# Relative-position attention with a top-2 routed eight-expert MLP

A Trainium2 kernel in raw Bass, and a series of changes to it. Each change is traced through the code, then its result is given.

The kernel runs three phases, `project`, `attend` and `mix`; `attend` walks 512 units, one per head of a batch entry and block of 128 query rows, as a software pipeline with peeled steps, a `Fori` loop of two heads per trip and a tail. For each unit TensorE forms scores, VectorE adds the skewed relative term and takes the row maximum, and ScalarE applies the exponential. TensorE then transposes the probabilities in four groups through the two PSUM banks of `t_ps`. ScalarE copies groups 0, 2 and 3 into `pt_full`, from which VectorE writes a high plane and GpSimd the low remainder, while VectorE splits group 1 straight from PSUM; TensorE multiplies both planes with the split value rows. The hand-overs of these groups are ordered by counting semaphores whose targets grow by a fixed count per unit.

## The inputs

The reference program's inputs, by name, type and shape:

~~~text
L0_attn_x: float32 [2, 2048, 256]
L0_attn_Wq: float32 [256, 256]
L0_attn_bq: float32 [256]
L0_attn_Wk: float32 [256, 256]
L0_attn_bk: float32 [256]
L0_attn_Wv: float32 [256, 256]
L0_attn_bv: float32 [256]
L0_attn_Wo: float32 [256, 256]
L0_attn_bo: float32 [256]
L0_attn_relative_k: float32 [511, 16]
L0_attn_relative_v: float32 [511, 16]
L0_ffn_router_w: float32 [8, 256]
L0_ffn_gate_w: float32 [8, 256, 512]
L0_ffn_gate_b: float32 [8, 512]
L0_ffn_up_w: float32 [8, 256, 512]
L0_ffn_up_b: float32 [8, 512]
L0_ffn_down_w: float32 [8, 512, 256]
L0_ffn_down_b: float32 [8, 256]
~~~

## The kernel

This version passes the check below. Parts that the changes do not touch are left out, as marked.

~~~python
import math
from contextlib import ExitStack
import concourse.bass as bass
from concourse import mybir
FP32 = mybir.dt.float32
BF16 = mybir.dt.bfloat16
FP16 = mybir.dt.float16
ALU = mybir.AluOpType
ACT = mybir.ActivationFunctionType
AX = mybir.AxisListType
P = 128
B, L, D, H, DK = 2, 2048, 256, 16, 16
MAXLEN = 256
TOK = B * L
BH = B * H
NB = L // P
KD = D // P
CH = 512
NCH = TOK // CH
TPC = CH // P
NE, F = 8, 512
FT = F // P
EPS = 1e-5
PARTS = 6 * DK
Q_PLANES = (0, 0, 1, 1, 0, 2)
K_PLANES = (0, 1, 0, 1, 2, 0)
M_LO, M_HI = -6, 2
WIN = (M_HI - M_LO + 1) * P
RELW = WIN + P
# ... lines 30 to 35 left out
def rel_groups(c):
    return -(-(blocks(c) + 1) // 4)
GROUPS_BH = sum(rel_groups(c) for c in range(NB))
GROUPS_BEFORE = [sum(rel_groups(i) for i in range(c)) for c in range(NB)]
STEP = 2 * NB
UNITS = BH * NB
HALF_C = NB // 2
SHIFTS = P // DK
SHIFT_GROUPS = P // SHIFTS
REL_BLOCKS = M_HI - M_LO + 1
TGROUPS = NB // 4
EDGE = 2 * MAXLEN - 1
LEFT0, LEFT_N = M_LO * P - (P - 1), P + SHIFTS
MAIN0, MAIN_N = -2 * P - (P - 1), 2 * P + P - 1 + 2 * P + 1
TABLE_N = LEFT_N + MAIN_N
TABLE_ROWS = 10 * P
# ... lines 52 to 58 left out
LAG_SKEW, LAG_S, LAG_E, LAG_T, LAG_PV = 2, 3, 4, 5, 6
LAG_RV = LAG_PV + HALF_C - 1
LAG_SEL = LAG_RV + HALF_C
LAG_O = LAG_SEL + 4
PEEL = LAG_O + 1
PROB_SCALE_LN = 12 * math.log(2.0)
WEIGHTS = ("gate_w", "up_w", "down_w")
W_SCALE = 16.0
TOPK = 2
GROUP = 256
HALVES = GROUP // P
NT = TOK // P
GROUPS = TOK * TOPK // GROUP + NE - 1
SLOTS = GROUPS * GROUP
CLEAR, CLEAR_P = SLOTS // NCH, 96
CAP = TOK // GROUP
PAD_T, PAD_E = NT // 2, NE // 2
assert SLOTS % NCH == 0 and CLEAR % CLEAR_P == 0
def rel_group_index(it, k):
    return it * (2 * GROUPS_BH) + (k // NB) * GROUPS_BH + GROUPS_BEFORE[k % NB]
ACT_GROUPS = (0, 2, 3)
DVE_GROUP = 1
def bank_items(k):
    scores = [("scores", k - LAG_S, bank) for bank in range(L // CH)] if k >= LAG_S else []
    return scores + [("rel", k, n) for n in range(rel_groups(k % NB))]
BANKS = 3
BANK_ITEMS = [item for k in range(PEEL + 2 * STEP + LAG_O) for item in bank_items(k)]
ITEM_INDEX = {item: i for i, item in enumerate(BANK_ITEMS)}
assert (ITEM_INDEX[("rel", PEEL + STEP, 0)] - ITEM_INDEX[("rel", PEEL, 0)]) % BANKS == 0
def kind_of(c, blk):
    return 1 if blk < c + M_LO else 2 if blk > c + M_HI else 0
def pieces(c, g):
    out = []
    for blk in range(4 * g, 4 * g + 4):
        near = kind_of(c, blk) == 0
        if out and out[-1][2] == near:
            out[-1][1] = blk + 1
        else:
            out.append([blk, blk + 1, near])
    return out
def half_range(half, d):
# ... lines 100 to 111 left out
def project(nc, hbm, keep):
    with ExitStack() as ctx:
        def sb(name, shape, dt=FP32):
            return ctx.enter_context(nc.sbuf_tensor(name, shape, dt))
        def sem(name):
            return ctx.enter_context(nc.semaphore(name))
        FULL = ((0, 0), (0, 1), (1, 0), (1, 1))
        NFULL = len(FULL)
# ... lines 120 to 145 left out
        psum = [ctx.enter_context(nc.psum_tensor(f"pa{i}", [P, CH], FP32)) for i in range(8)]
# ... lines 147 to 189 left out
        def _(sp):
# ... lines 191 to 250 left out
            sp.nop(nofuse=True)
            sp.wait_ge(s_rkd, 16 * len(K_PLANES))
            sp.nop(nofuse=True)
            sp.wait_ge(s_tbr, 64)
# ... lines 255 to 263 left out
        @block.gpsimd
        def _(pool):
            ident, pick, shift_mask = keep["ident"], keep["pick"], keep["shift_mask"]
            nc.gpsimd.memset(blank[:, :], 0.0).then_inc(s_bl, 1)
            nc.gpsimd.memset(ident[:, :], 0.0).then_inc(s_pre, 1)
            nc.gpsimd.memset(pick[:, :], 0.0).then_inc(s_pre, 1)
            nc.gpsimd.memset(shift_mask[:, :], 1.0).then_inc(s_pre, 1)
            pool.wait_ge(s_pre, 3)
            nc.gpsimd.affine_select(out=ident[:, :], in_=ident[:, :], compare_op=ALU.not_equal,
                                    fill=1.0, base=0, pattern=[[-1, P]], channel_multiplier=1).then_inc(s_id, 1)
            for j in range(SHIFTS):
                if j:
                    pool.wait_ge(s_id, j + 1)
                nc.gpsimd.affine_select(out=pick[:, :], in_=pick[:, :], compare_op=ALU.not_equal, fill=1.0,
                                        base=-DK * j, pattern=[[-1, DK]], channel_multiplier=1).then_inc(s_id, 1)
            nc.gpsimd.affine_select(out=shift_mask[:, :], in_=shift_mask[:, :], compare_op=ALU.is_ge, fill=0.0,
                                    base=-DK * (SHIFTS - 1), pattern=[[DK, SHIFTS]], channel_multiplier=1).then_inc(s_id, 1)
            pool.wait_ge(s_id, SHIFTS + 2)
            nc.gpsimd.affine_select(out=shift_mask[:, :], in_=shift_mask[:, :], compare_op=ALU.is_ge, fill=0.0,
                                    base=DK * SHIFTS - 1, pattern=[[-DK, SHIFTS]], channel_multiplier=-1).then_inc(s_id, 1)
            def step(gg, par, first, last):
                g = gg * 2 + par
                for v in range(NFULL):
                    pool.wait_ge(s_mid, g * NFULL + v + 1)
                    pool.nop(nofuse=True)
                    nc.gpsimd.tensor_tensor(planes[:, v, 2, :], rest[:, v, :], planes[:, v, 1, :],
                                            ALU.subtract).then_inc(s_pl, 1)
            chunks(pool, step)
        @block.scalar
# ... lines 293 to 300 left out
            def step(gg, par, first, last):
                g = gg * 2 + par
                if not (last and par):
                    deviations(*((gg, 1) if par == 0 else (gg + 1, 0)))
                def middle(v):
                    act.wait_ge(s_fr, g * NFULL + v + 1)
                    nc.scalar.copy(planes[:, v, 1, :], rest[:, v, :]).then_inc(s_mid, 1)
                for v, (kind, half) in enumerate(FULL):
                    act.wait_ge(s_qk, g * NFULL + v + 1)
                    if not (first and par == 0):
                        act.wait_ge(s_fr, (g - 1) * NFULL + v + 1)
                    bias, scale = (bq, 1.0) if kind == 0 else (kbias, DK ** -0.5)
                    nc.scalar.activation(full[:, v, :], qk_ps[half][:, :], ACT.Identity,
                                         bias=bias[:, half:half + 1], scale=scale).then_inc(s_f, 1)
                    if v >= 1:
                        middle(v - 1)
                middle(NFULL - 1)
            chunks(act, step)
        @block.vector
        def _(dve):
# ... lines 321 to 340 left out
            def relative_values():
                nc.vector.tensor_copy(table_parts[:, 0, :], table[:, :]).then_inc(s_tb, 1)
                dve.wait_ge(s_tb, 1)
                nc.vector.tensor_tensor(table_parts[:, 1, :], table[:, :], table_parts[:, 0, :],
                                        ALU.subtract).then_inc(s_tb, 1)
            relative_values()
            def relative_keys():
                dve.wait_ge(s_rk, 16)
                nc.vector.tensor_copy(rk_parts[:, 0, :], rk[:, :]).then_inc(s_rkp, 1)
                dve.wait_ge(s_rkp, 1)
                nc.vector.tensor_tensor(rk_rest[:, :], rk[:, :], rk_parts[:, 0, :], ALU.subtract).then_inc(s_rkp, 1)
                dve.wait_ge(s_rkp, 2)
                nc.vector.tensor_copy(rk_parts[:, 1, :], rk_rest[:, :]).then_inc(s_rkp, 1)
                dve.wait_ge(s_rkp, 3)
                nc.vector.tensor_tensor(rk_parts[:, 2, :], rk_rest[:, :], rk_parts[:, 1, :],
                                        ALU.subtract).then_inc(s_rkp, 1)
            def step(gg, par, first, last):
                g = gg * 2 + par
                dve.wait_ge(s_xt, g + 1)
                for k in range(KD):
                    ins = nc.vector.tensor_copy(xc[par][:, k, :], xt_ps[k][:, :])
                ins.then_inc(s_xc, 1)
                if not (last and par):
                    if not (first and par == 0):
                        dve.wait_ge(s_xw[1 - par], (gg + par) * 16)
                    normalise(*((gg, 1) if par == 0 else (gg + 1, 0)))
                for v in range(NFULL):
                    i = g * NFULL + v
                    dve.wait_ge(s_f, i + 1)
                    if not (first and par == 0):
                        dve.wait_ge(s_plw[v], g * 16)
                    nc.vector.tensor_copy(planes[:, v, 0, :], full[:, v, :]).then_inc(s_hi, 1)
                    dve.wait_ge(s_hi, i + 1)
                    nc.vector.tensor_tensor(rest[:, v, :], full[:, v, :], planes[:, v, 0, :],
                                            ALU.subtract).then_inc(s_fr, 1)
                for t in range(TPC):
                    if t % 2 == 0:
                        dve.wait_ge(s_v, g * 3 + t // 2 + 1)
                    ins = nc.vector.tensor_tensor(
                        v_all[:, :, g * TPC + t, :],
                        v_ps[t // 2][:, (t % 2) * D:(t % 2 + 1) * D].rearrange("p (h d) -> p h d", h=H),
                        bv[:, :].rearrange("p (h d) -> p h d", h=H), ALU.add)
                    if t % 2:
                        ins.then_inc(s_ve, 1)
                dve.wait_ge(s_v, g * 3 + 3)
                nc.vector.tensor_copy(keep["logits"][:, bass.ds(g * TPC, TPC), :],
                                      r_ps[:, 0:TPC * NE].rearrange("p (t e) -> p t e", t=TPC)).then_inc(s_ve, 1)
                if first and par:
                    relative_keys()
# ... lines 390 to 394 left out
            def step(gg, par, first, last):
                g = gg * 2 + par
                start = first and par == 0
                pe.wait_ge(s_xn, g + 1)
                if not start:
                    pe.wait_ge(s_xc, g)
                for k in range(KD):
                    for t in range(TPC):
                        ins = nc.tensor.transpose(xt_ps[k][:, t * P:(t + 1) * P],
                                                  xn[:, par, t, k * P:(k + 1) * P], keep["ident"][:, :])
                ins.then_inc(s_xt, 1)
                pe.wait_ge(s_xc, g + 1)
                for v, (kind, half) in enumerate(FULL):
                    if not (start and v < 2):
                        pe.wait_ge(s_f, g * NFULL + v - 1)
                    for k in range(KD):
                        ins = nc.tensor.matmul(qk_ps[half][:, :], (wq, wk)[kind][:, k, half * P:(half + 1) * P],
                                               xc[par][:, k, :], start=(k == 0), stop=(k == KD - 1))
                    ins.then_inc(s_qk, 1)
                for t in range(TPC):
                    if t % 2 == 0 and not start:
                        pe.wait_ge(s_ve, (g - 1) * 3 + t // 2 + 1)
                    for k in range(KD):
                        ins = nc.tensor.matmul(v_ps[t // 2][:, (t % 2) * D:(t % 2 + 1) * D],
                                               xc[par][:, k, t * P:(t + 1) * P], wv[:, k, :],
                                               start=(k == 0), stop=(k == KD - 1))
                    if t % 2:
                        ins.then_inc(s_v, 1)
                if not start:
                    pe.wait_ge(s_ve, g * 3)
                for t in range(TPC):
                    for k in range(KD):
                        ins = nc.tensor.matmul(r_ps[:, t * NE:(t + 1) * NE], xc[par][:, k, t * P:(t + 1) * P],
                                               wr[:, k, :], start=(k == 0), stop=(k == KD - 1))
                ins.then_inc(s_v, 1)
            chunks(pe, step)
def attend(nc, hbm, keep):
    with ExitStack() as ctx:
        def sb(name, shape, dt=FP32):
            return ctx.enter_context(nc.sbuf_tensor(name, shape, dt))
        def sem(name):
            return ctx.enter_context(nc.semaphore(name))
        VERSIONS = 3
        VW = 3 * DK
        RING_SUMS = 2 * NB
        V_STAGES = [(0, part) for part in range(4)] + [(v, part) for v in (1, 2) for part in range(-1, 4)]
# ... lines 441 to 461 left out
        psum = [ctx.enter_context(nc.psum_tensor(f"pb{i}", [P, CH], FP32)) for i in range(8)]
        score_ps, t_ps, o_ps, s_ps, r_ps = psum[:BANKS], psum[3:5], psum[5], psum[6], psum[7]
        s_stk = [sem(f"b_stacks{i}") for i in range(2)]
        s_vi = [sem(f"b_v_in{i}") for i in range(2)]
        s_vp = sem("b_v_parts")
        s_g = sem("b_rel_product")
        s_ge = sem("b_rel_on_chip")
        s_gw = [sem(f"b_rel_stored{i}") for i in range(2)]
        s_gr = [sem(f"b_skewed{i}") for i in range(2)]
        s_s = sem("b_scores")
        s_add = sem("b_scores_added")
        s_nm = sem("b_neg_max")
        s_rm = sem("b_raw_max")
        s_exp = sem("b_exp")
        s_t = sem("b_transposed")
        s_ea = sem("b_t_evac_act")
        s_hi = sem("b_high")
        s_lo = sem("b_low")
        s_hd = sem("b_high_dve")
        s_pv = sem("b_pt_used")
        s_or = sem("b_out_read")
        s_rl = sem("b_rel_values")
        s_rle = sem("b_rel_values_on_chip")
        s_sel = sem("b_rel_values_picked")
        s_o1 = sem("b_out_steps")
        s_o = sem("b_out")
        s_ow = [sem(f"b_out_stored{i}") for i in range(2)]
        block = ctx.enter_context(nc.Block())
        HALF_STEP = STEP // HALF_C
        def skew_src(slot, width):
            return bass.AP(hbm["rel_scratch"].tensor, slot * P * RELW + P - 1, [[RELW - 1, P], [1, width]])
        def pipeline(eng, step):
            for k in range(PEEL):
                step(0, k)
            with eng.Fori(0, UNITS // STEP - 2) as it:
                for k in range(PEEL, PEEL + STEP):
                    step(it, k)
            for k in range(PEEL, 2 * STEP + LAG_O + HALF_C):
                step(UNITS // STEP - 2, k)
        def exists(it, k):
            return k >= 0 and (not isinstance(it, int) or STEP * it + k < UNITS)
        def half_at(k, lag):
            return (k - lag) // HALF_C, (k - lag) % HALF_C
# ... lines 505 to 511 left out
        def wait_bank(it, kind, k, n):
# ... lines 513 to 515 left out
            if i >= 0:
# ... lines 517 to 519 left out
                else:
                    nc.tensor.wait_ge(s_ge, rel_group_index(it, u) + m + 1)
        def load_stacks(sp, it, head, planes=range(6)):
            b = head % 2
            for s in planes:
                rows = bass.ds((it + head // 2) * DK, DK)
                sp.dma_start(q_stack[b][DK * s:DK * (s + 1), :],
                             hbm["planes"][0, Q_PLANES[s], rows, b * L:(b + 1) * L]).then_inc(s_stk[b], 16)
                sp.dma_start(k_stack[b][DK * s:DK * (s + 1), :],
                             hbm["planes"][1, K_PLANES[s], rows, b * L:(b + 1) * L]).then_inc(s_stk[b], 16)
        def load_v(sp, it, head):
            b = head % 2
            src = hbm["v_rows"][bass.ds(it + head // 2, 1), :, b * NB:(b + 1) * NB, :]
            sp.dma_start(v_in[b][:, :, :], src.rearrange("o p n d -> p (o n) d")).then_inc(s_vi[b], 16)
        STK = 12 * 16
        def near_block(half, part, c, d, a, z):
            return pt_near[half][:, part, c % HALF_C, d - M_LO, a:z]
        def pt_piece(c, part, a, z, near):
            if near:
                rows = pt_near[c // HALF_C][:, part, c % HALF_C, :, :].rearrange("p n l -> p (n l)")
                return rows[:, (a - c - M_LO) * P:(z - c - M_LO) * P]
            g = a // 4
            if g < 3:
                rows = pt_near[0][:, part, g, :, :].rearrange("p n l -> p (n l)")
            else:
                rows = pt_far[:, part, :]
            return rows[:, (a - 4 * g) * P:(z - 4 * g) * P]
        @block.sync
        def _(sp):
            load_stacks(sp, 0, 0)
            load_v(sp, 0, 0)
            def step(it, k):
                u = k
                if exists(it, u):
                    c = u % NB
                    for n in range(rel_groups(c)):
                        sp.wait_ge(s_ge, rel_group_index(it, u) + n + 1)
                        sp.nop(nofuse=True)
                        if n == 0 and u >= 2:
                            sp.wait_ge(s_gr[u % 2], uses(it, u - 2, 2, 16))
                            sp.nop(nofuse=True)
                        w = min(CH, (blocks(c) + 1) * P - n * CH)
                        sp.dma_start(hbm["rel_scratch"][u % 2, :, n * CH:n * CH + w],
                                     rel[n][:, 0:w]).then_inc(s_gw[u % 2], 16)
                u = k - 1
                if exists(it, u):
                    sp.wait_ge(s_gw[u % 2], stored(it, u))
                    sp.nop(nofuse=True)
                    if u >= 2:
                        sp.wait_ge(s_add, it * (4 * STEP) + 4 * (u - 1))
                        sp.nop(nofuse=True)
                    w = blocks(u % NB) * P
                    sp.dma_start(skewed[u % 2][:, 0:w], skew_src(u % 2, w)).then_inc(s_gr[u % 2], 16)
                if 4 <= k % NB < 10 and exists(it, (k // NB + 1) * NB):
                    head = k // NB + 1
                    if head >= 2 and k % NB == 4:
                        sp.wait_ge(s_s, it * (4 * STEP) + 4 * NB * (head - 1))
                        sp.nop(nofuse=True)
                    load_stacks(sp, it, head, [k % NB - 4])
                    if k % NB == 4:
                        if head >= 2:
                            sp.wait_ge(s_vp, it * (2 * len(V_STAGES)) + (head - 1) * len(V_STAGES))
                            sp.nop(nofuse=True)
                        load_v(sp, it, head)
                h, i = half_at(k, LAG_O)
                if i == HALF_C - 1 and h >= 0 and exists(it, h * HALF_C):
                    sp.wait_ge(s_o, it * HALF_STEP + h + 1)
                    sp.nop(nofuse=True)
                    b, n0 = (h // 2) % 2, ((h // 2) % 2) * NB + (h % 2) * HALF_C
                    dst = hbm["attn"][bass.ds(it + h // 4, 1), :, n0:n0 + HALF_C, :]
                    sp.dma_start(dst.rearrange("o p n d -> p (o n) d"), out[h % 2][:, :, :]).then_inc(s_ow[h % 2], 16)
# ... lines 591 to 595 left out
        def _(pool):
            def v_part(it, head, stage):
                b = head % 2
                version, part = V_STAGES[stage]
                n = it * (2 * len(V_STAGES)) + head * len(V_STAGES)
                if stage == 0:
                    pool.wait_ge(s_vi[b], it * 16 + (head // 2 + 1) * 16)
                    if head >= 2:
                        pool.wait_ge(s_pv, it * (4 * STEP) + 4 * NB * (head - 1))
                    pool.nop(nofuse=True)
                else:
                    pool.wait_ge(s_vp, n + stage)
                    pool.nop(nofuse=True)
                parts = v_head[b][:, version, :, :, :]
                full = v_full if version else v_in[b]
                if part == -1:
                    end = keep[("rv_lo", "rv_hi")[version - 1]][:, :].rearrange("p (o d) -> p o d", o=1)
                    ins = nc.gpsimd.tensor_tensor(v_full[:, :, :], v_in[b][:, :, :], end.to_broadcast([P, NB, DK]), ALU.add)
                if part == 0:
                    ins = nc.gpsimd.tensor_copy(parts[:, :, 0, :], full[:, :, :])
                if part == 1:
                    ins = nc.gpsimd.tensor_tensor(v_rest[:, :, :], full[:, :, :], parts[:, :, 0, :], ALU.subtract)
                if part == 2:
                    ins = nc.gpsimd.tensor_copy(parts[:, :, 1, :], v_rest[:, :, :])
                if part == 3:
                    ins = nc.gpsimd.tensor_tensor(parts[:, :, 2, :], v_rest[:, :, :], parts[:, :, 1, :], ALU.subtract)
                ins.then_inc(s_vp, 1)
            def low_part(it, u, e):
                c, g = u % NB, ACT_GROUPS[e]
                pool.wait_ge(s_hi, it * (3 * STEP) + 3 * u + e + 1)
                pool.nop(nofuse=True)
                parts = pieces(c, g)
                for a, z, near in parts:
                    ins = nc.gpsimd.tensor_tensor(
                        pt_piece(c, 1, a, z, near), pt_full[e][:, (a - 4 * g) * P:(z - 4 * g) * P],
                        pt_piece(c, 0, a, z, near), ALU.subtract)
                ins.then_inc(s_lo, 1)
            def step(it, k):
                u = k - LAG_T
                if exists(it, u):
                    for e in range(len(ACT_GROUPS)):
                        low_part(it, u, e)
                if 6 <= k % NB < 13 and exists(it, (k // NB + 1) * NB):
                    for j in range(2):
                        v_part(it, k // NB + 1, 2 * (k % NB - 6) + j)
            for stage in range(len(V_STAGES)):
                v_part(0, 0, stage)
            pipeline(pool, step)
        @block.tensor
        def _(pe):
# ... lines 646 to 654 left out
            def score_bank(it, k, bank):
                c, head = k % NB, k // NB
                wait_bank(it, "scores", k, bank)
                ps = bank_of("scores", k, bank)
                nc.tensor.matmul(ps[:, :], q_stack[head % 2][:, c * P:(c + 1) * P],
                                 k_stack[head % 2][:, bank * CH:(bank + 1) * CH], start=True, stop=True).then_inc(s_s, 1)
            def transposes(it, u, g):
                if g == 0:
                    pe.wait_ge(s_exp, it * STEP + u + 1)
                if g >= 2:
                    if g - 2 == DVE_GROUP:
                        pe.wait_ge(s_hd, it * (2 * STEP) + 2 * u + 2)
                    else:
                        pe.wait_ge(s_ea, it * (3 * STEP) + 3 * u + 1)
                elif u >= 1:
                    pe.wait_ge(s_ea, it * (3 * STEP) + 3 * (u - 1) + 2 + g)
                for i in range(4):
                    blk = 4 * g + i
                    ins = nc.tensor.transpose(t_ps[g % 2][:, i * P:(i + 1) * P],
                                              scores[u % 2][:, blk * P:(blk + 1) * P], keep["ident"][:, :])
                ins.then_inc(s_t, 1)
            def values(it, u, g):
                c, head = u % NB, u // NB
                i = c % HALF_C
                if g == DVE_GROUP:
                    pe.wait_ge(s_hd, it * (2 * STEP) + 2 * u + 2)
                else:
                    pe.wait_ge(s_lo, it * (3 * STEP) + 3 * u + ACT_GROUPS.index(g) + 1)
                if g == 0 and c == 0:
                    pe.wait_ge(s_vp, it * (2 * len(V_STAGES)) + (head + 1) * len(V_STAGES))
                if g == 0 and i == 0 and u >= HALF_C:
                    pe.wait_ge(s_or, it * HALF_STEP + u // HALF_C)
                for a, z, near in pieces(c, g):
                    high, low = (pt_piece(c, part, a, z, near) for part in range(2))
                    for blk in range(a, z):
                        cols = slice((blk - a) * P, (blk - a + 1) * P)
                        rhs = v_head[head % 2][:, kind_of(c, blk), blk, :, :].rearrange("p r d -> p (r d)")
                        for part, src in enumerate((high, low)):
                            ins = nc.tensor.matmul(o_ps[:, i * VW:(i + 1) * VW], src[:, cols], rhs,
                                                   start=(blk == 0 and part == 0), stop=(blk == NB - 1 and part == 1))
                ins.then_inc(s_pv, 1)
            def rel_values(it, h, j, quarter):
                half = h % 2
                if quarter == 0 and j % 4 == 0:
                    if h or j:
                        pe.wait_ge(s_rle, it * (2 * HALF_STEP) + 2 * h + j // 4)
                    if j == 0:
                        u = h * HALF_C + HALF_C - 1
                        pe.wait_ge(s_lo, it * (3 * STEP) + 3 * u + 3)
                        pe.wait_ge(s_hd, it * (2 * STEP) + 2 * u + 2)
                a = 2 * j + quarter // 2
                ds = range(M_LO, M_HI + 1)
                order = (0, 1, -1, -2, 2, -3, -4, -5, -6)
                order = order[:5] if quarter % 2 == 0 else order[5:]
                cols = (a % HALF_C) * (HALF_C * SHIFTS)
                acc = r_ps[:, cols:cols + HALF_C * SHIFTS].rearrange("p (c b) -> p c b", c=HALF_C)
                for d in order:
                    c0, c1 = half_range(half, d)
                    w = table_window(d, a) * DK
                    for n, (table, part) in enumerate((("table_high", 0), ("table_high", 1), ("table_low", 0))):
                        ins = nc.tensor.matmul(
                            acc[:, c0:c1, :], keep[table][:, w:w + P],
# ... lines 717 to 730 left out
            def step(it, k):
                work = []
                if exists(it, k - LAG_S):
                    work += [(score_bank, k - LAG_S, bank) for bank in range(4)]
                if exists(it, k):
                    work += [(rel_group, k, n) for n in range(rel_groups(k % NB))]
                h, j = half_at(k, LAG_RV)
                rel_on = h >= 0 and exists(it, h * HALF_C)
                for g in range(TGROUPS):
                    if exists(it, k - LAG_T):
                        transposes(it, k - LAG_T, g)
                    for f, a, n in work[2 * g:2 * g + 2]:
                        f(it, a, n)
                    if exists(it, k - LAG_PV):
                        values(it, k - LAG_PV, g)
                    if rel_on:
                        rel_values(it, h, j, g)
                h, j = half_at(k, LAG_SEL)
                if h >= 0 and j < 4 and exists(it, h * HALF_C):
                    for i in range(2 * j, 2 * j + 2):
                        pick_values(it, h, i)
            pipeline(pe, step)
        @block.scalar
        def _(act):
            def rel_evac(it, k, n):
                act.wait_ge(s_g, rel_group_index(it, k) + n + 1)
                if n == 0 and k >= 1:
                    act.wait_ge(s_gw[(k - 1) % 2], stored(it, k - 1))
                w = min(CH, (blocks(k % NB) + 1) * P - n * CH)
                nc.scalar.copy(rel[n][:, 0:w], bank_of("rel", k, n)[:, 0:w]).then_inc(s_ge, 1)
            def exponentials(it, u):
                act.wait_ge(s_nm, it * STEP + u + 1)
                nc.scalar.activation(scores[u % 2][:, :], scores[u % 2][:, :], ACT.Exp,
                                     bias=exp_bias[:, u % 2:u % 2 + 1],
                                     accum_out=sums[:, u % RING_SUMS:u % RING_SUMS + 1]).then_inc(s_exp, 1)
            def evacuate(it, u, e):
                act.wait_ge(s_t, it * (4 * STEP) + 4 * u + ACT_GROUPS[e] + 1)
                if u >= 1:
                    act.wait_ge(s_lo, it * (3 * STEP) + 3 * (u - 1) + e + 1)
                nc.scalar.copy(pt_full[e][:, :], t_ps[ACT_GROUPS[e] % 2][:, :]).then_inc(s_ea, 1)
            def step(it, k):
                n = rel_groups(k % NB) if exists(it, k) else 0
                evac = exists(it, k - LAG_T)
                if evac:
                    evacuate(it, k - LAG_T, 0)
                if n > 0:
                    rel_evac(it, k, 0)
                if exists(it, k - LAG_E):
                    exponentials(it, k - LAG_E)
                if evac:
                    evacuate(it, k - LAG_T, 1)
                if n > 1:
                    rel_evac(it, k, 1)
                if evac:
                    evacuate(it, k - LAG_T, 2)
                if n > 2:
                    rel_evac(it, k, 2)
            pipeline(act, step)
        @block.vector
        def _(dve):
            def add_bank(it, k, bank):
                c = k % NB
                lo = window(c)[0]
                dve.wait_ge(s_s, it * (4 * STEP) + 4 * k + bank + 1)
                if bank == 0:
                    dve.wait_ge(s_gr[k % 2], uses(it, k, 2, 16))
                    if k >= 2:
                        dve.wait_ge(s_exp, it * STEP + k - 1)
                if k >= 2:
                    dve.wait_ge(s_t, it * (4 * STEP) + 4 * (k - 2) + bank + 1)
                dve.nop(nofuse=True)
                ps = bank_of("scores", k, bank)
                for n, (bk_, a, z, kind) in enumerate(segments(c)):
                    if bk_ != bank:
                        continue
                    col = {-1: 0, 0: a - (c + lo) * P, 1: blocks(c) * P - 1}[kind]
                    other = skewed[k % 2][:, col:col + (z - a if kind == 0 else 1)]
                    if kind:
                        other = other.to_broadcast([P, z - a])
                    ins = nc.vector.tensor_tensor_reduce(
                        out=scores[k % 2][:, a:z], in0=ps[:, a - bank * CH:z - bank * CH],
                        in1=other, scale=1.0, scalar=-3.0e38, op0=ALU.add, op1=ALU.max,
                        accum_out=part_max[:, k % 2, n:n + 1])
                ins.then_inc(s_add, 1)
            def raw_maximum(it, k):
                dve.wait_ge(s_add, it * (4 * STEP) + 4 * k + 4)
                nc.vector.tensor_reduce(neg_max[:, k % 2:k % 2 + 1], part_max[:, k % 2, 0:len(segments(k % NB))],
                                        axis=AX.X, op=ALU.max, negate=True).then_inc(s_rm, 1)
            def maximum(it, k):
                dve.wait_ge(s_rm, it * STEP + k + 1)
                nc.vector.tensor_scalar(exp_bias[:, k % 2:k % 2 + 1], neg_max[:, k % 2:k % 2 + 1], PROB_SCALE_LN,
                                        None, ALU.add).then_inc(s_nm, 1)
            def wait_pt_free(it, u, g):
                c = u % NB
                if g == 0 and c % HALF_C == 0 and u >= 2 * HALF_C:
                    dve.wait_ge(s_rl, it * (2 * HALF_STEP) + 2 * (u // HALF_C - 1))
                if u >= 1:
                    dve.wait_ge(s_pv, it * (4 * STEP) + 4 * (u - 1) + g + 1)
            def high_part(it, u, e):
                c, g = u % NB, ACT_GROUPS[e]
                dve.wait_ge(s_ea, it * (3 * STEP) + 3 * u + e + 1)
                wait_pt_free(it, u, g)
                for a, z, near in pieces(c, g):
                    ins = nc.vector.tensor_copy(pt_piece(c, 0, a, z, near), pt_full[e][:, (a - 4 * g) * P:(z - 4 * g) * P])
                ins.then_inc(s_hi, 1)
            def split_group(it, u):
                c, g = u % NB, DVE_GROUP
                dve.wait_ge(s_t, it * (4 * STEP) + 4 * u + g + 1)
                wait_pt_free(it, u, g)
                parts = pieces(c, g)
                for a, z, near in parts:
                    ins = nc.vector.tensor_copy(pt_piece(c, 0, a, z, near),
                                                t_ps[g % 2][:, (a - 4 * g) * P:(z - 4 * g) * P])
                ins.then_inc(s_hd, 1)
                dve.wait_ge(s_hd, it * (2 * STEP) + 2 * u + 1)
                for n, (a, z, near) in enumerate(parts):
                    ins = nc.vector.tensor_tensor(pt_piece(c, 1, a, z, near),
                                                  t_ps[g % 2][:, (a - 4 * g) * P:(z - 4 * g) * P],
                                                  pt_piece(c, 0, a, z, near), ALU.subtract)
                ins.then_inc(s_hd, 1)
            def read_out(it, h):
                dve.wait_ge(s_pv, it * (4 * STEP) + 4 * HALF_C * (h + 1))
                if h >= 2:
                    dve.wait_ge(s_o, it * HALF_STEP + h - 1)
                o = o_ps[:, 0:HALF_C * VW].rearrange("p (c r n) -> p c n r", c=HALF_C, r=3)
                nc.vector.tensor_reduce(o_sum[h % 2][:, :, :], o, axis=AX.X, op=ALU.add).then_inc(s_or, 1)
            def mask_values(it, h, part):
                dve.wait_ge(s_rl, it * (2 * HALF_STEP) + 2 * h + part + 1)
                if part == 0 and h:
# ... lines 860 to 878 left out
            def step(it, k):
                a, t = k - LAG_S, k - LAG_T
                adding, turning = exists(it, a), exists(it, t)
                h, j = half_at(k, LAG_PV + HALF_C)
                if j == 0 and h >= 0 and exists(it, h * HALF_C):
                    read_out(it, h)
                h, j = half_at(k, LAG_RV + 4)
                if j == 0 and h >= 0 and exists(it, h * HALF_C):
                    mask_values(it, h, 0)
                h, j = half_at(k, LAG_RV + 8)
                if j == 0 and h >= 0 and exists(it, h * HALF_C):
                    mask_values(it, h, 1)
                if adding:
                    add_bank(it, a, 0)
                if turning:
                    high_part(it, t, 0)
                    split_group(it, t)
                if adding:
                    add_bank(it, a, 1)
                    add_bank(it, a, 2)
                if turning:
                    high_part(it, t, 1)
                if adding:
                    add_bank(it, a, 3)
                if turning:
                    high_part(it, t, 2)
                if adding:
                    raw_maximum(it, a)
                h, j = half_at(k, LAG_O)
                if j == 0 and h >= 0 and exists(it, h * HALF_C):
                    output(it, h)
                if adding:
                    maximum(it, a)
            pipeline(dve, step)
def mix(nc, hbm, keep):
    with ExitStack() as ctx:
        def sb(name, shape, dt=FP32):
            return ctx.enter_context(nc.sbuf_tensor(name, shape, dt))
        def sem(name):
            return ctx.enter_context(nc.semaphore(name))
        RING = 4
        PIECES = NE * len(WEIGHTS)
# ... lines 921 to 967 left out
        psum = [ctx.enter_context(nc.psum_tensor(f"pc{i}", [P, CH], FP32)) for i in range(8)]
# ... lines 969 to 1074 left out
        @block.gpsimd
        def _(pool):
            nc.gpsimd.iota(index_i[:, :, :], pattern=[[0, NT], [1, NE]], base=-NE, channel_multiplier=0).then_inc(s_ix, 1)
            pool.wait_ge(s_ix, 1)
            nc.gpsimd.tensor_copy(index[:, :, :], index_i[:, :, :]).then_inc(s_ix, 1)
            nc.gpsimd.memset(ones[:, :], 1.0).then_inc(s_tri, 1)
            pool.wait_ge(s_tri, 1)
            nc.gpsimd.affine_select(out=earlier[:, :], in_=ones[:, :], compare_op=ALU.is_ge,
                                    fill=0.0, base=0, pattern=[[1, P]], channel_multiplier=-1).then_inc(s_tri, 1)
# ... lines 1084 to 1088 left out
            nc.gpsimd.iota(order_i[:, :, :], pattern=[[1, GROUPS], [0, NE - 1]], base=0,
                           channel_multiplier=0).then_inc(s_ix, 1)
            pool.wait_ge(s_ix, 10)
            nc.gpsimd.tensor_copy(fill[:, :, :], fill_i[:, :, :]).then_inc(s_ix, 1)
            nc.gpsimd.tensor_copy(order[:, :, :], order_i[:, :, :]).then_inc(s_ix, 1)
            pool.wait_ge(s_slot, 1)
            for n in range(NT):
                i = n % RING
                pool.wait_ge(s_xn[i], 16 * (n // RING + 1))
                for r in range(TOPK):
                    nc.gpsimd.indirect_dma_start(
                        out=hbm["x_slots"][:, :], out_offset=bass.IndirectOffsetOnAxis(slot[:, r, n:n + 1], 0),
                        in_=rows_in[i][:, 0, :], in_offset=None).then_inc(s_sc[i], 16)
            for i in range(3):
                pool.wait_ge(s_yw[i], 16 * len(range(i, GROUPS, 3)))
            for n in range(NT):
                i = n % RING
                if n >= RING:
                    pool.wait_ge(s_c2, n - RING + 1)
                for r in range(TOPK):
                    nc.gpsimd.indirect_dma_start(
# ... lines 1110 to 1168 left out
        def _(dve):
# ... lines 1170 to 1240 left out
            def low_piece(n):
                dve.wait_ge(s_wh, n + 1)
                w, e = WEIGHTS[n % len(WEIGHTS)], n // len(WEIGHTS)
                nc.vector.scalar_tensor_tensor(out=low[w][:, e, :], in0=stage[n % RING][:, :], scalar=W_SCALE,
                                               in1=high[w][:, e, :], op0=ALU.mult, op1=ALU.subtract).then_inc(s_wl, 1)
            def add_tile(n):
                dve.wait_ge(s_p, n + 1)
# ... lines 1248 to 1251 left out
            for n in range(NT):
                dve.wait_ge(s_t, n + 1)
                if n >= 2:
                    dve.wait_ge(s_p, n - 1)
# ... lines 1256 to 1264 left out
            def group_low(g):
                dve.wait_ge(s_xh, g + 1)
                nc.vector.tensor_tensor(xt_low[g % 2][:, :, :], xt_ps[:, :].rearrange("p (k n) -> p k n", k=KD),
                                        xt_high[g % 2][:, :, :], ALU.subtract).then_inc(s_xl, 1)
            def hidden(g, f, e):
                pr = f // 2
# ... lines 1271 to 1278 left out
            def hidden_low(g, pr):
                dve.wait_ge(s_hh, 2 * g + pr + 1)
                nc.vector.scalar_tensor_tensor(out=hid_low[g % 2][:, 2 * pr:2 * pr + 2, :], in0=hid[pr][:, :, :],
                                               scalar=1.0 / W_SCALE, in1=hid_high[g % 2][:, 2 * pr:2 * pr + 2, :],
                                               op0=ALU.mult, op1=ALU.subtract).then_inc(s_hl, 1)
            dve.wait_ge(s_own, 1)
            group_low(0)
# ... lines 1286 to 1309 left out
        def _(pe):
# ... lines 1311 to 1327 left out
            for n in range(NT):
# ... lines 1329 to 1334 left out
                nc.tensor.transpose(psum[n % 2][0:NE + 1, KD * P:(KD + 1) * P], gates[:, n, :],
                                    keep["ident"][:, :]).then_inc(s_t, 1)
                if n:
                    project_tile(n - 1)
# ... lines 1339 to 1342 left out
            def transposes(g):
                i = g % RING
                pe.wait_ge(s_xg[i], 16 * (g // RING + 1))
                if g:
                    pe.wait_ge(s_xl, g)
                for k in range(KD):
                    for half in range(HALVES):
                        ins = nc.tensor.transpose(xt_ps[:, k * GROUP + half * P:k * GROUP + (half + 1) * P],
                                                  rows_in[i][:, half, k * P:(k + 1) * P], keep["ident"][:, :])
                ins.then_inc(s_xt, 1)
# ... lines 1353 to 1393 left out
GATE_LINKS = 2 + 4 + 11 + 1 + 5
def program(nc, hbm):
    with ExitStack() as ctx:
        def sb(name, shape, dt=FP32):
            return ctx.enter_context(nc.sbuf_tensor(name, shape, dt))
# ... lines 1399 to 1402 left out
        hbm["x_norm"] = nc.dram_tensor("x_norm_scratch", (TOK, D), FP32, kind="Internal").ap()
        hbm["x_slots"] = nc.dram_tensor("x_slots_scratch", (SLOTS, D), FP32, kind="Internal").ap()
        hbm["y_slots"] = nc.dram_tensor("y_slots_scratch", (SLOTS, D), FP32, kind="Internal").ap()
        hbm["planes"] = nc.dram_tensor("planes_scratch", (2, 3, D, TOK), BF16, kind="Internal").ap()
        hbm["rel_scratch"] = nc.dram_tensor("rel_scratch", (2, P, RELW), FP32, kind="Internal").ap()
        hbm["v_rows"] = nc.dram_tensor("v_rows_scratch", (H, P, NT, DK), FP32, kind="Internal").ap()
        hbm["attn"] = nc.dram_tensor("attn_scratch", (H, P, NT, DK), FP32, kind="Internal").ap()
        hbm["table"] = nc.dram_tensor("table_scratch", (2, TABLE_ROWS, DK), FP16, kind="Internal").ap()
        with ExitStack() as inner:
            def sbi(name, shape, dt=FP32):
                return inner.enter_context(nc.sbuf_tensor(name, shape, dt))
# ... lines 1414 to 1423 left out
def kernel(**inputs):
# ... lines 1425 to 1448 left out
    hbm = {n: nc.dram_tensor(f"in_{n}", v.shape, mybir.dt.from_np(v.dtype), kind="ExternalInput").ap()
           for n, v in arrays.items()}
    hbm["out"] = nc.dram_tensor("out", (TOK, D), FP32, kind="ExternalOutput").ap()
# ... lines 1452 to 1455 left out
~~~

## The check

Each version is built for the chip and then run in the instruction-level simulator with its race detector on. The run must end, and the outputs must be finite and agree with the reference within bounds. A version can fail by a data race (a PSUM bank conflict among them), a semaphore race, a deadlock, NaN or inf, wrong values, a read of memory that it has not written, or a refusal by the build. The simulator fills memory that was never written with NaN and refuses most reads of bytes that still belong to an earlier tile.

## Change 1, to the kernel above

This one passes the check and is taken as given; some later changes start from it.

~~~diff
--- before.py
+++ after.py
@@ -76,8 +76,7 @@
 assert SLOTS % NCH == 0 and CLEAR % CLEAR_P == 0
 def rel_group_index(it, k):
     return it * (2 * GROUPS_BH) + (k // NB) * GROUPS_BH + GROUPS_BEFORE[k % NB]
-ACT_GROUPS = (0, 2, 3)
-DVE_GROUP = 1
+ACT_GROUPS = (0, 1, 2, 3)
 def bank_items(k):
     scores = [("scores", k - LAG_S, bank) for bank in range(L // CH)] if k >= LAG_S else []
     return scores + [("rel", k, n) for n in range(rel_groups(k % NB))]
@@ -578,7 +577,7 @@
                     load_stacks(sp, it, head, [k % NB - 4])
                     if k % NB == 4:
                         if head >= 2:
-                            sp.wait_ge(s_vp, it * (2 * len(V_STAGES)) + (head - 1) * len(V_STAGES))
+                            sp.wait_ge(s_vp, it * 24 + (head - 2) * 12 + 12)
                             sp.nop(nofuse=True)
                         load_v(sp, it, head)
                 h, i = half_at(k, LAG_O)
@@ -622,7 +621,7 @@
                 ins.then_inc(s_vp, 1)
             def low_part(it, u, e):
                 c, g = u % NB, ACT_GROUPS[e]
-                pool.wait_ge(s_hi, it * (3 * STEP) + 3 * u + e + 1)
+                pool.wait_ge(s_hi, it * (4 * STEP) + 4 * u + e + 1)
                 pool.nop(nofuse=True)
                 parts = pieces(c, g)
                 for a, z, near in parts:
@@ -661,13 +660,8 @@
             def transposes(it, u, g):
                 if g == 0:
                     pe.wait_ge(s_exp, it * STEP + u + 1)
-                if g >= 2:
-                    if g - 2 == DVE_GROUP:
-                        pe.wait_ge(s_hd, it * (2 * STEP) + 2 * u + 2)
-                    else:
-                        pe.wait_ge(s_ea, it * (3 * STEP) + 3 * u + 1)
-                elif u >= 1:
-                    pe.wait_ge(s_ea, it * (3 * STEP) + 3 * (u - 1) + 2 + g)
+                if 4 * u + g >= 2:
+                    pe.wait_ge(s_ea, it * (4 * STEP) + 4 * u + g - 1)
                 for i in range(4):
                     blk = 4 * g + i
                     ins = nc.tensor.transpose(t_ps[g % 2][:, i * P:(i + 1) * P],
@@ -676,10 +670,7 @@
             def values(it, u, g):
                 c, head = u % NB, u // NB
                 i = c % HALF_C
-                if g == DVE_GROUP:
-                    pe.wait_ge(s_hd, it * (2 * STEP) + 2 * u + 2)
-                else:
-                    pe.wait_ge(s_lo, it * (3 * STEP) + 3 * u + ACT_GROUPS.index(g) + 1)
+                pe.wait_ge(s_lo, it * (4 * STEP) + 4 * u + g + 1)
                 if g == 0 and c == 0:
                     pe.wait_ge(s_vp, it * (2 * len(V_STAGES)) + (head + 1) * len(V_STAGES))
                 if g == 0 and i == 0 and u >= HALF_C:
@@ -700,8 +691,7 @@
                         pe.wait_ge(s_rle, it * (2 * HALF_STEP) + 2 * h + j // 4)
                     if j == 0:
                         u = h * HALF_C + HALF_C - 1
-                        pe.wait_ge(s_lo, it * (3 * STEP) + 3 * u + 3)
-                        pe.wait_ge(s_hd, it * (2 * STEP) + 2 * u + 2)
+                        pe.wait_ge(s_lo, it * (4 * STEP) + 4 * u + 4)
                 a = 2 * j + quarter // 2
                 ds = range(M_LO, M_HI + 1)
                 order = (0, 1, -1, -2, 2, -3, -4, -5, -6)
@@ -766,23 +756,24 @@
             def evacuate(it, u, e):
                 act.wait_ge(s_t, it * (4 * STEP) + 4 * u + ACT_GROUPS[e] + 1)
                 if u >= 1:
-                    act.wait_ge(s_lo, it * (3 * STEP) + 3 * (u - 1) + e + 1)
+                    act.wait_ge(s_lo, it * (4 * STEP) + 4 * (u - 1) + e + 1)
                 nc.scalar.copy(pt_full[e][:, :], t_ps[ACT_GROUPS[e] % 2][:, :]).then_inc(s_ea, 1)
             def step(it, k):
                 n = rel_groups(k % NB) if exists(it, k) else 0
                 evac = exists(it, k - LAG_T)
                 if evac:
                     evacuate(it, k - LAG_T, 0)
+                    evacuate(it, k - LAG_T, 1)
                 if n > 0:
                     rel_evac(it, k, 0)
                 if exists(it, k - LAG_E):
                     exponentials(it, k - LAG_E)
                 if evac:
-                    evacuate(it, k - LAG_T, 1)
+                    evacuate(it, k - LAG_T, 2)
                 if n > 1:
                     rel_evac(it, k, 1)
                 if evac:
-                    evacuate(it, k - LAG_T, 2)
+                    evacuate(it, k - LAG_T, 3)
                 if n > 2:
                     rel_evac(it, k, 2)
             pipeline(act, step)
@@ -828,26 +819,11 @@
                     dve.wait_ge(s_pv, it * (4 * STEP) + 4 * (u - 1) + g + 1)
             def high_part(it, u, e):
                 c, g = u % NB, ACT_GROUPS[e]
-                dve.wait_ge(s_ea, it * (3 * STEP) + 3 * u + e + 1)
+                dve.wait_ge(s_ea, it * (4 * STEP) + 4 * u + e + 1)
                 wait_pt_free(it, u, g)
                 for a, z, near in pieces(c, g):
                     ins = nc.vector.tensor_copy(pt_piece(c, 0, a, z, near), pt_full[e][:, (a - 4 * g) * P:(z - 4 * g) * P])
                 ins.then_inc(s_hi, 1)
-            def split_group(it, u):
-                c, g = u % NB, DVE_GROUP
-                dve.wait_ge(s_t, it * (4 * STEP) + 4 * u + g + 1)
-                wait_pt_free(it, u, g)
-                parts = pieces(c, g)
-                for a, z, near in parts:
-                    ins = nc.vector.tensor_copy(pt_piece(c, 0, a, z, near),
-                                                t_ps[g % 2][:, (a - 4 * g) * P:(z - 4 * g) * P])
-                ins.then_inc(s_hd, 1)
-                dve.wait_ge(s_hd, it * (2 * STEP) + 2 * u + 1)
-                for n, (a, z, near) in enumerate(parts):
-                    ins = nc.vector.tensor_tensor(pt_piece(c, 1, a, z, near),
-                                                  t_ps[g % 2][:, (a - 4 * g) * P:(z - 4 * g) * P],
-                                                  pt_piece(c, 0, a, z, near), ALU.subtract)
-                ins.then_inc(s_hd, 1)
             def read_out(it, h):
                 dve.wait_ge(s_pv, it * (4 * STEP) + 4 * HALF_C * (h + 1))
                 if h >= 2:
@@ -892,16 +868,16 @@
                     add_bank(it, a, 0)
                 if turning:
                     high_part(it, t, 0)
-                    split_group(it, t)
+                    high_part(it, t, 1)
                 if adding:
                     add_bank(it, a, 1)
                     add_bank(it, a, 2)
                 if turning:
-                    high_part(it, t, 1)
+                    high_part(it, t, 2)
                 if adding:
                     add_bank(it, a, 3)
                 if turning:
-                    high_part(it, t, 2)
+                    high_part(it, t, 3)
                 if adding:
                     raw_maximum(it, a)
                 h, j = half_at(k, LAG_O)
~~~

## Change 2, on top of change 1

~~~diff
--- before.py
+++ after.py
@@ -577,7 +577,7 @@
                     load_stacks(sp, it, head, [k % NB - 4])
                     if k % NB == 4:
                         if head >= 2:
-                            sp.wait_ge(s_vp, it * 24 + (head - 2) * 12 + 12)
+                            sp.wait_ge(s_vp, it * (2 * len(V_STAGES)) + (head - 1) * len(V_STAGES))
                             sp.nop(nofuse=True)
                         load_v(sp, it, head)
                 h, i = half_at(k, LAG_O)
@@ -621,7 +621,7 @@
                 ins.then_inc(s_vp, 1)
             def low_part(it, u, e):
                 c, g = u % NB, ACT_GROUPS[e]
-                pool.wait_ge(s_hi, it * (4 * STEP) + 4 * u + e + 1)
+                pool.wait_ge(s_hi, it * (3 * STEP) + 3 * u + e + 1)
                 pool.nop(nofuse=True)
                 parts = pieces(c, g)
                 for a, z, near in parts:
~~~

The change writes the `s_vp` wait before `load_v` in terms of `len(V_STAGES)` and makes the `s_hi` wait in `low_part` count three increments per unit. Two things are to be checked: whether the `s_vp` wait covers every `v_part` read of `v_in[b]` from two heads earlier, and whether `low_part` reads a high plane only after `high_part` has written it for that unit.

`V_STAGES` has 14 entries, so `it * (2 * len(V_STAGES)) + (head - 1) * len(V_STAGES)` counts every stage of all heads through head - 2. The reads of `v_in[b]` are stages 0, 1, 4 and 9 of those 14. The refill is covered.

`high_part` raises `s_hi` four times per unit, but `low_part` now asks for `3 * u + e + 1`. At unit 0 the two agree. At unit 1, e = 0, `low_part` asks for 4, which is unit 0's `high_part` of index 3; unit 1's own `high_part` of index 0 is increment 5. Pool can therefore read `pt_full[0]` for unit 1 once unit 0 is done.

`evacuate` writes `pt_full[0]` for unit 1 after `s_t` reaches 5 and `s_lo` reaches 1, the latter being unit 0's read. Neither wait stands behind Pool's unit 1 read, and Pool's wait does not stand behind this copy, so the two race. Pool also reads unit 1's high plane before it is written, but `high_part` writes that plane only after this same copy raises `s_ea` to 5, so the `pt_full[0]` conflict is met first.

Verdict: it fails with a data race.

Result: the version failed with a data race.

~~~text
RaceCondition: Single-core race (core 0)
WRITE(pt_full0) without proper synchronization with prior op READ(pt_full0) which is Pool instruction #72, but this WRITE is only synchronized with Pool instructions through #68.
Prior Instruction I-3538 :  PL TensorTensor out=[dt.float16@pt_near0_set+11008:[[18432, 128], [1, 512]]] in=[dt.float32@pt_full0_set:[[512, 128], [1, 512]], dt.float16@pt_near0_set+1792:[[18432, 128], [1, 512]]] op=AluOpType.subtract  update:S[b_low]++1
Current Instruction I-17958 : ACT TensorCopy wait:S[b_low]>=1 out=[dt.float32@pt_full0_set:[[512, 128], [1, 512]]] in=[dt.float32@pb3_set:[[512, 128], [1, 512]]]  update:S[b_t_evac_act]++1
~~~

## Change 3, on top of change 1

This one passes the check and is taken as given; a later change starts from it.

~~~diff
--- before.py
+++ after.py
@@ -476,7 +476,6 @@
         s_ea = sem("b_t_evac_act")
         s_hi = sem("b_high")
         s_lo = sem("b_low")
-        s_hd = sem("b_high_dve")
         s_pv = sem("b_pt_used")
         s_or = sem("b_out_read")
         s_rl = sem("b_rel_values")
@@ -577,7 +576,7 @@
                     load_stacks(sp, it, head, [k % NB - 4])
                     if k % NB == 4:
                         if head >= 2:
-                            sp.wait_ge(s_vp, it * 24 + (head - 2) * 12 + 12)
+                            sp.wait_ge(s_vp, it * (2 * len(V_STAGES)) + (head - 1) * len(V_STAGES))
                             sp.nop(nofuse=True)
                         load_v(sp, it, head)
                 h, i = half_at(k, LAG_O)
~~~

## Change 4, to the kernel above

~~~diff
--- before.py
+++ after.py
@@ -766,13 +766,14 @@
             def evacuate(it, u, e):
                 act.wait_ge(s_t, it * (4 * STEP) + 4 * u + ACT_GROUPS[e] + 1)
                 if u >= 1:
-                    act.wait_ge(s_lo, it * (3 * STEP) + 3 * (u - 1) + e + 1)
+                    act.wait_ge(s_lo, it * (4 * STEP) + 4 * (u - 1) + e + 1)
                 nc.scalar.copy(pt_full[e][:, :], t_ps[ACT_GROUPS[e] % 2][:, :]).then_inc(s_ea, 1)
             def step(it, k):
                 n = rel_groups(k % NB) if exists(it, k) else 0
                 evac = exists(it, k - LAG_T)
                 if evac:
                     evacuate(it, k - LAG_T, 0)
+                    evacuate(it, k - LAG_T, 1)
                 if n > 0:
                     rel_evac(it, k, 0)
                 if exists(it, k - LAG_E):
~~~

The change makes `evacuate` wait for `s_lo` at four increments per unit and adds an `evacuate` call with index 1 right after index 0 in the scalar engine's `step`. Two things are to be checked: whether `low_part` raises `s_lo` to each value that `evacuate` awaits, and whether the `s_ea` increments per unit match the counts assumed by `transposes` and `high_part`.

`ACT_GROUPS` is `(0, 2, 3)`, so `low_part` raises `s_lo` three times per unit, while `evacuate` asks for `4 * (u - 1) + e + 1`. Unit 1 asks for 1 to 3, which unit 0 supplies. At unit 4 the first wait asks for 13, while units 0 to 3 supply 12. The awaited count differs from the right one from unit 2 on, but unit 0 skips this wait altogether, and the other place breaks at unit 0.

The scalar engine now calls `evacuate` with indices 0, 1, 1, 2: four `s_ea` increments per unit, against the three counted in `high_part` and `transposes`. At unit 0 the first copy of index 1 brings `s_ea` to 2, which releases `high_part` of index 1 to read `pt_full[1]`. The second copy of index 1 writes `pt_full[1]` again. It waits for `s_t` at 3, which the first copy already had, and `if u >= 1:` drops its `s_lo` wait.

In between, `rel_evac` waits on `s_g` and `s_gw`, and `exponentials` on unit 1's `maximum`, one vector step earlier. None stands behind `high_part`'s read, so the second write of `pt_full[1]` races with it.

Verdict: it fails with a data race.

Result: the version failed with a data race.

~~~text
RaceCondition: Single-core race (core 0)
WRITE(pt_full1) without proper synchronization with prior op READ(pt_full1) which is DVE instruction #267, but this WRITE is only synchronized with DVE instructions through #264.
Prior Instruction I-20461 : DVE TensorCopy wait:S[b_t_evac_act]>=2 out=[dt.float16@pt_near0_set+2304:[[18432, 128], [1, 512]]] in=[dt.float32@pt_full1_set:[[512, 128], [1, 512]]]  update:S[b_high]++1
Current Instruction I-17875 : ACT TensorCopy wait:S[b_transposed]>=3 out=[dt.float32@pt_full1_set:[[512, 128], [1, 512]]] in=[dt.float32@pb3_set:[[512, 128], [1, 512]]]  update:S[b_t_evac_act]++1
~~~

## Change 5, on top of change 3

~~~diff
--- before.py
+++ after.py
@@ -755,7 +755,7 @@
             def evacuate(it, u, e):
                 act.wait_ge(s_t, it * (4 * STEP) + 4 * u + ACT_GROUPS[e] + 1)
                 if u >= 1:
-                    act.wait_ge(s_lo, it * (4 * STEP) + 4 * (u - 1) + e + 1)
+                    act.wait_ge(s_lo, it * (3 * STEP) + 3 * (u - 1) + e + 1)
                 nc.scalar.copy(pt_full[e][:, :], t_ps[ACT_GROUPS[e] % 2][:, :]).then_inc(s_ea, 1)
             def step(it, k):
                 n = rel_groups(k % NB) if exists(it, k) else 0
~~~

The change makes the `s_lo` wait in `evacuate` count three increments per unit instead of four. Two things are to be checked: whether `low_part` has finished reading `pt_full[e]` for the preceding unit before `evacuate` overwrites it, and whether `high_part`, which waits on `s_ea`, has also finished its read of that buffer by then.

`low_part` raises `s_lo` four times per unit, so its read of `pt_full[e]` for unit u - 1 is increment 4(u - 1) + e + 1. `evacuate` now asks for `3 * (u - 1) + e + 1`. At unit 1 both give e + 1. At unit 2, e = 0, the wait asks for 4, while unit 1's read of `pt_full[0]` is increment 5; count 4 is only unit 0's index 3.

The other wait asks for `s_t` at 9, `transposes` of unit 2, group 0. In PE's `step` that call precedes `values` of unit 1, group 0, the first PE wait for `s_lo` at 5. Neither wait stands behind Pool's unit 1 subtraction, so the copy into `pt_full[0]` races with Pool's read of it. The shortfall grows by one each unit.

`high_part` is tied to this wait through `s_hi`: unit 1's `low_part` of index 0 waits for `s_hi` at 5, that unit's first `high_part`. An `s_lo` count of 4 carries only `s_hi` at 4, unit 0's last, so the shortened wait no longer carries the vector engine's unit 1 read either.

Verdict: it fails with a data race.

Result: the version failed with a data race.

~~~text
RaceCondition: Single-core race (core 0)
WRITE(pt_full0) without proper synchronization with prior op READ(pt_full0) which is Pool instruction #72, but this WRITE is only synchronized with Pool instructions through #71.
Prior Instruction I-3538 :  PL TensorTensor out=[dt.float16@pt_near0_set+11008:[[18432, 128], [1, 512]]] in=[dt.float32@pt_full0_set:[[512, 128], [1, 512]], dt.float16@pt_near0_set+1792:[[18432, 128], [1, 512]]] op=AluOpType.subtract  update:S[b_low]++1
Current Instruction I-18035 : ACT TensorCopy wait:S[b_low]>=4 out=[dt.float32@pt_full0_set:[[512, 128], [1, 512]]] in=[dt.float32@pb3_set:[[512, 128], [1, 512]]]  update:S[b_t_evac_act]++1
~~~
